# A change to a kernel

A Trainium2 kernel in raw Bass. Each change is traced through the code before it is run; then its result is given, and at the end why.

## The inputs

From the reference program:

~~~python
kernel_name = 'mk_decoder_preln_d2_seqx_r8_73dbb5'
~~~

The reference program's inputs, by name, type and shape:

~~~text
x: float32 [16, 56, 256]
ctx_2048: float32 [16, 1500, 256]
mask_BxSx4224_bf0: bool [16, 56, 528]
L0_attn_W_qkv: float32 [8192, 256]
L0_attn_W_z: float32 [4096, 256]
L0_attn_W_b: float32 [32, 256]
L0_attn_W_a: float32 [32, 256]
L0_attn_conv_w: float32 [8192, 4]
L0_attn_dt_bias: float32 [32]
L0_attn_A_log: float32 [32]
L0_attn_norm_w: float32 [128]
L0_attn_W_out: float32 [256, 4096]
L0_xattn_wq: float32 [256, 256]
L0_xattn_wk: float32 [256, 256]
L0_xattn_wv: float32 [256, 256]
L0_xattn_wo: float32 [256, 256]
L0_ffn_gate_w: float32 [8, 256]
L0_ffn_w1: float32 [8, 512, 256]
L0_ffn_w2: float32 [8, 256, 512]
L0_ffn_w3: float32 [8, 512, 256]
L1_attn_Wq: float32 [256, 256]
L1_attn_bq: float32 [256]
L1_attn_Wk: float32 [128, 256]
L1_attn_bk: float32 [128]
L1_attn_Wv: float32 [128, 256]
L1_attn_bv: float32 [128]
L1_attn_Wo: float32 [256, 256]
L1_attn_bo: float32 [256]
L1_attn_rand_matrix: float32 [8, 16]
L1_xattn_Wq: float32 [256, 2048]
L1_xattn_Wk: float32 [256, 512]
L1_xattn_Wv: float32 [256, 512]
L1_xattn_Wo: float32 [2048, 256]
L1_xattn_q_norm_w: float32 [128]
L1_xattn_k_norm_w: float32 [128]
L1_ffn_W_r: float32 [8, 256]
L1_ffn_b_r: float32 [8]
L1_ffn_W1: float32 [1024, 256]
L1_ffn_b1: float32 [1024]
L1_ffn_W2: float32 [256, 1024]
L1_ffn_b2: float32 [256]
L1_ffn_A1: float32 [8, 8, 256]
L1_ffn_B1: float32 [8, 1024, 8]
L1_ffn_A2: float32 [8, 8, 1024]
L1_ffn_B2: float32 [8, 256, 8]
~~~

## The kernel

This version passes the check below. Parts that the changes do not touch are left out, as marked.

~~~python
from collections import namedtuple
from contextlib import ExitStack
import numpy as np
import concourse.bass as bass
from concourse import mybir
F32 = mybir.dt.float32
F32R = mybir.dt.float32r
ALU = mybir.AluOpType
ACT = mybir.ActivationFunctionType
AX = mybir.AxisListType
BATCH, SEQ, HID = 16, 56, 256
PAIRS = BATCH // 2
PT = 2 * SEQ
TOK = BATCH * SEQ
HALF = TOK // 2
HPAIRS = PAIRS // 2
CC = HID // 128
BANK = 512
SPLIT_TERMS = ((0, 0), (0, 1), (1, 0))
NK, DK, NV, KC = 16, 128, 32, 4
VPK = NV // NK
GROUPS = 4
GK = NK // GROUPS
GV = GK * VPK
SYS = PAIRS * GV
UNITS = PAIRS * GV // 4
BLK = SEQ // 2
CTX, KT = 1500, 125
NKT = CTX // KT
KS = 500
# ... lines 31 to 37 stand in the diff
AF = AD // 2
QKH = AH + AHKV
XH, XKV, XD = 16, 4, 128
XG = XH // XKV
GDN_BATCHES = 3
class Shared:
    pass
def sb(nc, ctx, name, shape, dt=F32):
    return ctx.enter_context(nc.sbuf_tensor(f"{name}_sb", list(shape), dt))
def pb(nc, ctx, name, banks):
    return ctx.enter_context(nc.psum_tensor(name, [128, banks, BANK], F32))
# ... lines 49 to 52 left out
def sems(nc, ctx, tag, names, pairs="", slots=""):
    ctx.callback(nc.all_engine_barrier)
    found = [sem(nc, ctx, f"{tag}_{n}") for n in names.split()]
    found += [[sem(nc, ctx, f"{tag}_{n}{j}") for j in range(2)] for n in pairs.split()]
    found += [[sem(nc, ctx, f"{tag}_{n}{j}") for j in range(ContextValues.SLOTS)] for n in slots.split()]
    return namedtuple("Semaphores", f"{names} {pairs} {slots}")(*found)
def load_constants(nc, k, t):
    with ExitStack() as ctx:
        s = sems(nc, ctx, "init", "loaded filled")
        block = ctx.enter_context(nc.Block())
        @block.sync
        def _(sp):
            sp.dma_start(k.x[:], t["x"].rearrange("(p q) d -> q p d", q=PT)).then_inc(s.loaded, 16)
            sp.dma_start(k.ident[:], t["ident"]).then_inc(s.loaded, 16)
            sp.wait_ge(s.loaded, 32)
        @block.gpsimd
        def _(pool):
            nc.gpsimd.memset(k.ones[:], 1.0).then_inc(s.filled, 1)
            nc.gpsimd.memset(k.minus_half[:], -0.5).then_inc(s.filled, 1)
            nc.gpsimd.memset(k.half[:], 0.5).then_inc(s.filled, 1)
            nc.gpsimd.memset(k.eps6[:], 1e-6).then_inc(s.filled, 1)
            pool.wait_ge(s.filled, 4)
def store_result(nc, k, out):
    with ExitStack() as ctx:
        s = sems(nc, ctx, "end", "stored")
        block = ctx.enter_context(nc.Block())
        @block.sync
        def _(sp):
            sp.dma_start(out.rearrange("(p q) d -> q p d", q=PT), k.x[:]).then_inc(s.stored, 16)
            sp.wait_ge(s.stored, 16)
def layernorm(nc, k, tag, loads, early=(), keep=None):
    with ExitStack() as ctx:
# ... lines 85 to 88 left out
        xn = keep if keep is not None else sb(nc, ctx, f"{tag}_xn", [PT, PAIRS, HID])
        ps = pb(nc, ctx, f"{tag}_ps", 4)
        s = sems(nc, ctx, tag, "loaded stats meanvar var_ready rstd_ready xn_ready turned copied")
        block = ctx.enter_context(nc.Block())
        @block.sync
        def _(sp):
            for dst, src in loads:
                sp.dma_start(dst, src).then_inc(s.loaded, 16)
            for dst, src, landed in early:
                sp.dma_start(dst, src).then_inc(landed, 16)
            sp.wait_ge(s.loaded, 16 * len(loads))
        @block.vector
        def _(dve):
# ... lines 102 to 112 left out
            for b in (1, 3):
                dve.wait_ge(s.turned, b + 1)
                nc.vector.tensor_copy(k.xnT[:, b % CC, (b // CC) * HALF:(b // CC + 1) * HALF],
                                      ps[:, b, 0:HALF]).then_inc(s.copied, 1)
        @block.gpsimd
        def _(pool):
            pool.wait_ge(s.var_ready, 1)
            nc.gpsimd.tensor_tensor(rstd[:], vareps[:], k.minus_half[0:PT, 0:PAIRS], ALU.pow)\
                .then_inc(s.rstd_ready, 1)
        @block.tensor
        def _(pe):
            for b in range(4):
                pe.wait_ge(s.xn_ready, HPAIRS * (b // CC + 1))
                for p in range(HPAIRS):
                    last = nc.tensor.transpose(ps[:, b, p * PT:(p + 1) * PT],
                                               xn[:, (b // CC) * HPAIRS + p, (b % CC) * 128:(b % CC + 1) * 128],
                                               k.ident[0:PT, 0:PT])
                last.then_inc(s.turned, 1)
        @block.scalar
        def _(act):
            for b in (0, 2):
                act.wait_ge(s.turned, b + 1)
                nc.scalar.copy(k.xnT[:, b % CC, (b // CC) * HALF:(b // CC + 1) * HALF],
                               ps[:, b, 0:HALF]).then_inc(s.copied, 1)
def overlap_view(tensor, base, count, width):
    first = tensor[:, base, 0:width]
    return bass.AP(tensor=first.tensor, offset=first.offset, ap=[list(first.ap[0]), [1, count], [1, width]])
def gdn_gates(nc, k, t):
    with ExitStack() as ctx:
        wba = sb(nc, ctx, "gg_wba", [128, CC, 2 * NV])
        rows = sb(nc, ctx, "gg_rows", [PT, 2 * NV])
# ... lines 144 to 154 left out
        ps = pb(nc, ctx, "gg_ps", 1)
        s = sems(nc, ctx, "gg", "product expb onep a_ready absa expa lna rate dt_ready done")
        block = ctx.enter_context(nc.Block())
        psv = ps[0:PT, 0, :].rearrange("q (p n) -> q p n", p=PAIRS)
        @block.tensor
        def _(pe):
            for p in range(PAIRS):
                for c in range(CC):
                    last = nc.tensor.matmul(psv[:, p, :], k.xnT[:, c, p * PT:(p + 1) * PT], wba[:, c, :],
                                            start=(c == 0), stop=(c == CC - 1))
            last.then_inc(s.product, 1)
        @block.scalar
        def _(act):
            act.wait_ge(s.product, 1)
            nc.scalar.activation(exp_b[:], psv[:, :, 0:NV], ACT.Exp, scale=-1.0).then_inc(s.expb, 1)
            nc.scalar.activation(rate[:], rows[:, NV:2 * NV], ACT.Exp).then_inc(s.rate, 1)
            act.wait_ge(s.absa, 1)
            nc.scalar.activation(exp_a[:], absa[:], ACT.Exp, scale=-1.0).then_inc(s.expa, 1)
            act.wait_ge(s.expa, 1)
            nc.scalar.activation(ln_a[:], exp_a[:], ACT.Ln, bias=1.0).then_inc(s.lna, 1)
# ... lines 175 to 206 left out
    block = ctx.enter_context(nc.Block())
# ... lines 208 to 214 left out
    def _(sp):
        for h in range(GK):
            if h >= 2:
                sp.wait_ge(s.conv_done, 4 * (grp * GK + h - 1))
            sp.dma_start(w[:, h % 2, :], t["gdn_w"][grp * GK + h]).then_inc(s.w_in[h % 2], 16)
# ... lines 220 to 352 left out
class ContextValues:
    SLOTS = 3
    def __init__(self, nc, k, t, s, ctx, tag, ps, batch, tiles_before):
        self.nc, self.k, self.t, self.s, self.ps = nc, k, t, s, ps
        self.batch, self.before = batch, tiles_before
# ... lines 358 to 362 left out
    def load(self, act, y):
        if y >= self.SLOTS:
            act.wait_ge(self.s.v_ps, self.before + 2 * (y - self.SLOTS + 1))
        src = self.t["c_ctxT"][self.batch + y // (NKT // 2)]
        lo = y % (NKT // 2) * 2 * KT
        act.dma_start(self.raw[:, y % self.SLOTS], src[:, :, lo:lo + 256]).then_inc(self.s.v_raw[y % self.SLOTS], 16)
# ... lines 369 to 392 left out
def gdn_systems_and_solve(nc, k, t, grp, s, ctx):
# ... lines 394 to 399 left out
    ps = pb(nc, ctx, "gv_ps", 4)
    ps_v = pb(nc, ctx, "gv_psv", 2)
    made = ContextValues(nc, k, t, s, ctx, "gv", ps_v, grp * GDN_BATCHES, grp * (GDN_BATCHES * NKT))
    block = ctx.enter_context(nc.Block())
    flat = lambda x: x.rearrange("m b r c -> m b (r c)")
# ... lines 405 to 412 left out
    def _(sp):
# ... lines 414 to 416 left out
        for part in range(4):
# ... lines 418 to 420 left out
            for half in range(2):
                for b in range(2):
                    r0 = half * SEQ + b * BLK
# ... lines 424 to 437 left out
        for half in range(2):
            for b in range(2):
                r0 = half * SEQ + b * BLK
# ... lines 441 to 549 left out
    ps = pb(nc, ctx, "go_ps", 8)
    Y, R, W, O, T, OUT = (0, 1), (2, 3), 4, 5, 6, 7
    block = ctx.enter_context(nc.Block())
# ... lines 553 to 559 left out
    def _(sp):
        sp.dma_start(wo[:], t["gdn_wo"][grp]).then_inc(s.wo_in, 16)
# ... lines 562 to 712 left out
        k.after = sb(nc, ctx, "after", [PT, PT])
# ... lines 714 to 749 left out
        ps = pb(nc, ctx, "cp_ps", 8)
        s = sems(nc, ctx, "cp", "product even odd padded")
        block = ctx.enter_context(nc.Block())
        @block.gpsimd
        def _(pool):
            nc.gpsimd.memset(k.qP[:, :, :, SEQ:], 0.0).then_inc(s.padded, 1)
            pool.wait_ge(s.padded, 1)
# ... lines 757 to 788 left out
        def _(act):
            for n in range(0, 16, 2):
                evacuate(act, n, nc.scalar.copy, nc.scalar.mul)
        @block.vector
        def _(dve):
            for n in range(1, 16, 2):
                evacuate(dve, n, nc.vector.tensor_copy, nc.vector.tensor_scalar_mul)
def context_softmax(nc, k, t):
    KEYS = CTX + SEQ
    SPAN = KEYS // 4
    NT = NKT + 1
    QT = 4
    LATER = PAIRS - 2
    with ExitStack() as ctx:
# ... lines 803 to 815 left out
        block = ctx.enter_context(nc.Block())
# ... lines 817 to 819 left out
        def _(sp):
            for p in range(2, PAIRS):
                loads = list(context_loads(k, t, p))
                sp.wait_ge(s.scored, p - 1)
                for dst, src, landed in loads[0:2]:
                    sp.dma_start(dst, src).then_inc(landed, 16)
                sp.wait_ge(s.pv, p - 1)
                for dst, src, landed in loads[2:4]:
                    sp.dma_start(dst, src).then_inc(landed, 16)
        @block.tensor
        def _(pe):
            def scores(p, spans):
# ... lines 832 to 834 left out
                for i in spans:
                    lo, hi = i * SPAN, min((i + 1) * SPAN, CTX)
# ... lines 837 to 898 left out
        def copy_probs(eng, copy, p, r, copied):
            tiles = range(r * QT, min(r * QT + QT, NT))
# ... lines 901 to 946 left out
def add_projection(nc, k, tag, w, srcT, chunks, bias=None):
    with ExitStack() as ctx:
        ps = pb(nc, ctx, f"{tag}_ps", 8)
        s = sems(nc, ctx, tag, "product biased added")
        block = ctx.enter_context(nc.Block())
        @block.tensor
        def _(pe):
            for p in range(PAIRS):
                for c in range(chunks):
                    last = nc.tensor.matmul(ps[0:PT, p, 0:HID], srcT[:, c, p * PT:(p + 1) * PT], w[:, c, :],
                                            start=(c == 0), stop=(c == chunks - 1))
                last.then_inc(s.product, 1)
        @block.vector
        def _(dve):
            if bias is not None:
                nc.vector.tensor_tensor(k.x[:], k.x[:], bias.unsqueeze(1).broadcast_to([PT, PAIRS, HID]),
                                        ALU.add).then_inc(s.biased, 1)
                dve.wait_ge(s.biased, 1)
            for p in range(PAIRS):
                dve.wait_ge(s.product, p + 1)
                nc.vector.tensor_tensor(k.x[:, p, :], k.x[:, p, :], ps[0:PT, p, 0:HID], ALU.add)\
                    .then_inc(s.added, 1)
def context_attention(nc, k, t):
    with ExitStack() as ctx:
# ... lines 971 to 976 left out
        k.ca = sems(nc, ctx, "ca", "", pairs="t_in n_in")
        context_projections(nc, k, t)
        context_softmax(nc, k, t)
def route(nc, k, tag, norm_tag, weight, bias, experts=8, loads=(), awaited=None,
          pool_work=None, act_work=None, keep=None):
    N = PAIRS * experts
    with ExitStack() as ctx:
# ... lines 984 to 993 left out
        same = sb(nc, ctx, f"{tag}_same", [PT, N, experts])
        tie = sb(nc, ctx, f"{tag}_tie", [PT, N, experts])
        before = sb(nc, ctx, f"{tag}_before", [PT, N, experts])
# ... lines 997 to 999 left out
        layernorm(nc, k, norm_tag, operands, keep=keep)
        ps = pb(nc, ctx, f"{tag}_ps", 1)
        s = sems(nc, ctx, tag, "product ex chain")
        block = ctx.enter_context(nc.Block())
# ... lines 1004 to 1007 left out
        def _(sp):
            for dst, src, loaded in loads:
                sp.dma_start(dst, src).then_inc(loaded, 16)
            if awaited is not None:
                sp.wait_ge(*awaited)
# ... lines 1013 to 1015 left out
        def _(pe):
            for p in range(PAIRS):
                for c in range(CC):
                    last = nc.tensor.matmul(ps[0:PT, 0, p * experts:(p + 1) * experts],
                                            k.xnT[:, c, p * PT:(p + 1) * PT], w[:, c, :],
                                            start=(c == 0), stop=(c == CC - 1))
            last.then_inc(s.product, 1)
        @block.scalar
        def _(act):
            if act_work is not None:
                act_work(act)
            act.wait_ge(s.chain, 3)
            nc.scalar.activation(ex[:], shifted[:], ACT.Exp).then_inc(s.ex, 1)
        @block.vector
        def _(dve):
            count = [0]
            def wait_all():
                dve.wait_ge(s.chain, count[0])
# ... lines 1034 to 1055 left out
            wait_all()
            step(nc.vector.tensor_tensor(cube(more), over_e(k.prob), over_j(k.prob), ALU.is_gt))
            step(nc.vector.tensor_tensor(cube(same), over_e(k.prob), over_j(k.prob), ALU.is_equal))
            wait_all()
            step(nc.vector.tensor_tensor(cube(tie), cube(same), earlier[:]
                                         .rearrange("q (e j) -> q e j", e=experts).unsqueeze(1)
                                         .broadcast_to([PT, PAIRS, experts, experts]), ALU.mult))
            wait_all()
# ... lines 1064 to 1073 stand in the diff
        over = sb(nc, ctx, "es_over", [128, E0, ECUTS])
        tiles = sb(nc, ctx, "es_tiles", [128, E0])
        before = sb(nc, ctx, "es_before", [128, E0, E0])
        first = sb(nc, ctx, "es_first", [128, E0])
        end = sb(nc, ctx, "es_end", [128, E0])
        place = sb(nc, ctx, "es_place", [PT, PAIRS, E0])
        chosen = sb(nc, ctx, "es_chosen", [PT, 2, PAIRS, E0])
        slotf = sb(nc, ctx, "es_slotf", [PT, 2, PAIRS])
        passed = sb(nc, ctx, "es_passed", [128, ETILES, E0])
        expert = sb(nc, ctx, "es_expert", [128, ETILES])
        rowf = sb(nc, ctx, "es_rowf", [128, ETILES])
        weighed = sb(nc, ctx, "es_weighed", [PT, 2, PAIRS, E0])
# ... lines 1086 to 1098 stand in the diff
            nc.tensor.matmul(count, plan[0:PT, 0:128], picked[:], start=True, stop=False)
            for p in range(PAIRS):
                last = nc.tensor.matmul(count[:, p + 1:, :], k.ones[0:PT, :],
# ... lines 1102 to 1107 stand in the diff
            def step(ins):
                ins.then_inc(s.planned, 1)
                done[0] += 1
            def settled():
                dve.wait_ge(s.planned, done[0])
            nc.vector.memset(picked[:, PAIRS, :], 0.0).then_inc(s.picked, 1)
            nc.vector.tensor_scalar(picked[:, 0:PAIRS, :], k.rank[:], 1.5, None, ALU.is_lt).then_inc(s.picked, 2)
            for m in range(2):
# ... lines 1116 to 1121 left out
            dve.wait_ge(s.counted, 1)
# ... lines 1123 to 1141 left out
            nc.vector.tensor_copy(k.slots[:], slotf[:]).then_inc(s.slots, 1)
# ... lines 1143 to 1148 left out
            settled()
            step(nc.vector.tensor_scalar(rowf[:], expert[:], float(E0 - 1), 128.0, ALU.min, ALU.mult))
            settled()
            nc.vector.tensor_scalar(k.rows[:], rowf[:], PART, None, ALU.add).then_inc(s.rows, 1)
            step(nc.vector.tensor_tensor(total[:], wraw[:, 0, :], wraw[:, 1, :], ALU.add))
            settled()
            step(nc.vector.reciprocal(rtotal[:], total[:]))
            settled()
# ... lines 1157 to 1262 stand in the diff
                    nc.vector.tensor_copy(flat(xT[:, i % 2]), pt[:, i % 2, 0:HID]).then_inc(s.xT, 1)
                i = n - 1
                if 0 <= i < ETILES:
                    dve.wait_ge(s.gated, i + 1)
                    dve.wait_ge(s.upped, 2 * i + 2)
                    if i >= 2:
                        dve.wait_ge(s.downed, i - 1)
                    nc.vector.tensor_tensor(flat(hid[:, i % 2]), gate[:, i % 2, :], up[:, i % 2 * 2 + 1, :],
# ... lines 1271 to 1296 stand in the diff
        k.prob = sb(nc, ctx, "rs_prob", [PT, PAIRS, E0])
        k.rank = sb(nc, ctx, "rs_rank", [PT, PAIRS, E0])
        k.wchoice = sb(nc, ctx, "rs_wchoice", [PT, 2, PAIRS])
# ... lines 1300 to 1317 stand in the diff
    PI = float(np.float32(np.pi))
    TWO_PI_HI = 6.28125
    TWO_PI_LO = 2 * np.pi - TWO_PI_HI
    with ExitStack() as ctx:
        w = sb(nc, ctx, "fp_w", [128, CC, 512])
        brow = sb(nc, ctx, "fp_brow", [PT, 512])
        cos = sb(nc, ctx, "fp_cos", [PT, AD])
# ... lines 1325 to 1341 left out
        ps = pb(nc, ctx, "fp_ps", 8)
        made = ContextValues(nc, k, t, k.fv, ctx, "fp", ps[:, 2:4], GROUPS * GDN_BATCHES, 0)
        s = sems(nc, ctx, "fp", "loaded product biased chain ssqm norm rnorm turned copied feat argued ready sined")
        block = ctx.enter_context(nc.Block())
        by_pair = lambda x, p: x[:, p * QKH:(p + 1) * QKH, :].rearrange("q h d -> q (h d)")
        @block.sync
        def _(sp):
            for dst, name in ((k.wo, "f_wo"), (k.bo, "f_bo")):
                sp.dma_start(dst[:], t[name]).then_inc(s.loaded, 16)
            made.load_weights(sp)
            sp.wait_ge(s.loaded, 32)
        @block.tensor
        def _(pe):
# ... lines 1355 to 1364 left out
            for turn in range(PAIRS + 1):
                if turn < PAIRS:
                    if turn >= 2:
                        pe.wait_ge(s.copied, turn - 1)
# ... lines 1369 to 1372 left out
                    last.then_inc(s.turned, 1)
# ... lines 1374 to 1376 left out
                pe.wait_ge(s.copied, p + 1)
# ... lines 1378 to 1384 left out
        def _(act):
# ... lines 1386 to 1391 left out
            for p in range(PAIRS):
                act.wait_ge(s.turned, p + 1)
                if p >= 2:
                    act.wait_ge(s.feat, p - 1)
                nc.scalar.copy(rotT[:, p % 2, :], ps[:, p % 2, 0:3 * PT]).then_inc(s.copied, 1)
# ... lines 1397 to 1400 left out
        def _(dve):
            count = [0]
            def step(ins):
                ins.then_inc(s.chain, 1)
                count[0] += 1
                dve.wait_ge(s.chain, count[0])
# ... lines 1407 to 1442 left out
def feature_mix(nc, k, t):
    QN, KN = AH * AD, AHKV * AD
    with ExitStack() as ctx:
# ... lines 1446 to 1450 left out
        ps = pb(nc, ctx, "fm_ps", 4)
        ps_v = pb(nc, ctx, "fm_psv", 2)
        FIRST = GROUPS * GDN_BATCHES + 1
        TILES = (BATCH - FIRST) * NKT
        made = ContextValues(nc, k, t, k.fv, ctx, "fm", ps_v, FIRST, NKT)
        s = sems(nc, ctx, "fm", "prod scored prod2 mixed out back turned copied")
        block = ctx.enter_context(nc.Block())
        @block.gpsimd
        def _(pool):
            for p in range(PAIRS):
                if p >= 2:
                    pool.wait_ge(s.scored, p - 1)
                feat = k.feat[:, p * QKH:(p + 1) * QKH, :]
                nc.gpsimd.tensor_tensor(prod[:, p % 2], feat[:, 0:AH, :].unsqueeze(2)
                                        .broadcast_to([PT, AH, AHKV, AD]),
                                        feat[:, AH:, :].unsqueeze(1).broadcast_to([PT, AH, AHKV, AD]),
                                        ALU.mult).then_inc(s.prod, 1)
# ... lines 1468 to 1480 left out
        def _(sp):
            made.load_weights(sp)
            for p in range(PAIRS):
                sp.wait_ge(s.mixed, p + 1)
                for e in range(2):
                    sp.dma_start(k.scratch_f[2 * p + e].rearrange("h t d -> t h d"),
                                 mixed[e * SEQ:(e + 1) * SEQ, p]).then_inc(s.out, 16)
            sp.wait_ge(s.out, 16 * BATCH)
            flat = k.scratch_f.rearrange("b h t d -> (b h t d)").rearrange("(p q n) -> q p n", q=PT, n=HID)
            sp.dma_start(again[:], flat).then_inc(s.back, 16)
# ... lines 1491 to 1503 left out
        def _(act):
            for y in range(made.SLOTS):
                made.load(act, y)
            for x in range(TILES):
                made.evict(act, x, TILES)
            made.finish(act, TILES)
            for b in range(4):
                act.wait_ge(s.turned, b + 1)
                nc.scalar.mul(k.oT[:, b % CC, (b // CC) * HALF:(b // CC + 1) * HALF], ps[:, b, 0:HALF],
                              2.0 / AD).then_inc(s.copied, 1)
def feature_attention(nc, k, t):
    with ExitStack() as ctx:
# ... lines 1516 to 1520 left out
        k.scratch_f = nc.dram_tensor("scratch_f", [BATCH, AH, SEQ, AD], F32, kind="Internal").ap()
# ... lines 1522 to 1532 left out
def grouped_queries(nc, k, t, pre):
    QUADS = PAIRS * XKV
    with ExitStack() as ctx:
# ... lines 1536 to 1546 left out
        ps = pb(nc, ctx, "gq_ps", 4)
        pt = pb(nc, ctx, "gq_pt", 2)
        s = sems(nc, ctx, "gq", "product squared ssq mean rms normed turned weight copied")
        out = [sem(nc, ctx, f"gq_out{j}") for j in range(2)]
        block = ctx.enter_context(nc.Block())
        quad = lambda x: x.rearrange("q (v n) -> q v n", v=4)
        @block.sync
        def _(sp):
            sp.dma_start(k.raw[:], t["x_ctxT"][0]).then_inc(pre.raw_in, 16)
            sp.dma_start(wraw[:], t["x_wk"]).then_inc(pre.w_in, 16)
            sp.wait_ge(pre.split, 2)
            sp.dma_start(k.raw[:], t["x_ctxT"][1]).then_inc(pre.raw_in, 16)
            for p in range(PAIRS):
                sp.wait_ge(s.copied, XKV * (p + 1))
                sp.dma_start(k.scratch_q[p], qT[:, p % 2]).then_inc(out[p % 2], 16)
            for j in range(2):
                sp.wait_ge(out[j], 16 * (PAIRS // 2))
# ... lines 1564 to 1584 left out
        def _(act):
            act.wait_ge(s.weight, 1)
            for u in range(QUADS + 2):
# ... lines 1588 to 1596 left out
                if v >= 0:
                    p, g = v // XKV, v % XKV
                    act.wait_ge(s.turned, v + 1)
                    if p >= 2:
                        act.wait_ge(out[p % 2], 16 * (p // 2))
                    nc.scalar.mul(qT[:, p % 2, :, g * 4:(g + 1) * 4, :].rearrange("d j h n -> d h j n"),
                                  pt[:, v % 2, 0:4 * PT].rearrange("d (h j n) -> d h j n", h=4, j=2), nws[:]).then_inc(s.copied, 1)
# ... lines 1604 to 1615 left out
        def _(dve):
            nc.vector.scalar_tensor_tensor(out=nws[:], in0=nw[:, 0:1], scalar=float(XD) ** -0.5, in1=nw[:, 1:2],
                                           op0=ALU.mult, op1=ALU.mult).then_inc(s.weight, 1)
            for u in range(QUADS):
# ... lines 1620 to 1632 left out
                if u >= 2:
                    dve.wait_ge(s.turned, u - 1)
# ... lines 1635 to 1637 left out
def grouped_softmax(nc, k, t, pre):
    HP = XH // 2
    TILES = [2, 2, 2, 2, 2, 2, 0, 0]
    FIRST = [sum(TILES[:h]) for h in range(HP + 1)]
    QT = 4
    PV = 2 * QT
    PIECES = NKT // QT
    ROUNDS = NKT // QT
    with ExitStack() as ctx:
# ... lines 1647 to 1668 left out
        s = sems(nc, ctx, "gx", "scored negmax exped rtotal probn pv stored projected added "
                 "k_ps k_sq k_ssq k_mean k_rms k_normed wo_in q_in q_high q_split k_high k_low", pairs="val_in")
        turned = [sem(nc, ctx, f"gx_turned{j}") for j in range(2)]
        copied = [sem(nc, ctx, f"gx_copied{j}") for j in range(2)]
        block = ctx.enter_context(nc.Block())
# ... lines 1674 to 1676 left out
        def plan(first, last):
            tasks, n = [], 0
            def turn(kind, e, x):
                nonlocal n
                tasks.append((kind, e, x, n % 2, n // 2))
                n += 1
# ... lines 1683 to 1686 left out
            for e in range(2 * HP):
                j, h = e // HP % 2, e % HP
                making = not (last and j == 1)
                made = list(range(FIRST[h - 1], FIRST[h])) if making and h else []
                tiles = list(range(FIRST[h], FIRST[h + 1])) if making else []
# ... lines 1692 to 1700 left out
                for tile in made:
                    if tile % QT == QT - 1 and not (last and tile // QT > 0):
                        tasks.append(("split", e, tile // QT, None, None))
                if e % 2 and (e > 1 or not first):
                    tasks.append(("late_values", e - 3, 0, 0, copies))
                if old:
                    turn("turn_probs", e - 1, ROUNDS - 1)
                tasks.append(("norm", e, 0, None, None))
                if h % 2 and not (last and j == 1 and h == HP - 1):
                    tasks.append(("low_keys", e, (h // 2 + 1) % XKV, None, None))
                if h == 0 and not (last and j == 1):
# ... lines 1712 to 1722 stand in the diff
                    tasks.append(("high_keys", e, (h // 2 + 1) % XKV, None, so_far()))
                if e == 1 and not first:
                    tasks.append(("project", -1, 0, None, None))
            return tasks
        def ending():
            tasks = [("turn_probs", -1, r, r % 2, r // 2) for r in range(ROUNDS)]
            uses = ((ROUNDS + 1) // 2, ROUNDS // 2)
            return tasks + [("early_values", -2, 0, (ROUNDS - 1) % 2, uses),
                            ("late_values", -2, 0, (ROUNDS - 1) % 2, uses), ("project", -1, 0, None, None)]
        def pairs(eng, task):
# ... lines 1733 to 1754 left out
        def _(sp):
            def load(n):
                sp.wait_ge(pre.split, 2 * n)
                sp.dma_start(k.raw[:], t["x_ctxT"][n]).then_inc(pre.raw_in, 16)
# ... lines 1759 to 1791 left out
        def _(pe):
            def make_keys(slot, count, tile, pieces, fresh=False):
                if tile % QT == 0:
                    pe.wait_ge(pre.split, 2 * pieces)
                if not fresh:
                    pe.wait_ge(s.k_normed, count - 1)
                lo = tile % QT * KT
# ... lines 1799 to 1803 left out
            def turn_keys(tile, count, bank, use):
                pe.wait_ge(s.k_normed, count + 1)
                pe.wait_ge(copied[bank], use)
# ... lines 1807 to 1809 left out
                last.then_inc(turned[bank], 1)
            def task(i, kind, e, n, bank, use):
# ... lines 1812 to 1825 left out
                elif kind == "turn_keys":
                    slot, count = key_tile(i, e, n)
                    turn_keys(n, count, bank, use)
                elif kind == "make_keys":
                    slot, count = key_tile(i, e, n)
                    pn = PIECES * (j + 1) + n // QT
                    make_keys(pn % 2, count, n, 2 * PIECES * i + pn + 1)
                elif kind == "turn_probs":
                    if n == 0:
                        pe.wait_ge(s.probn, step + 1)
                    pe.wait_ge(copied[bank], use)
# ... lines 1837 to 2009 left out
def lora_slots(nc, k, a1):
    ER = E1 * R1
    with ExitStack() as ctx:
        chosen = sb(nc, ctx, "ls_chosen", [PT, 2, PAIRS, E1])
        z = sb(nc, ctx, "ls_z", [PT, 2, PAIRS, 128])
        ps = pb(nc, ctx, "ls_ps", 1)
        pt = pb(nc, ctx, "ls_pt", 4)
        s = sems(nc, ctx, "ls", "product onehot chosen weight scaled zeroed masked turned copied low summed")
        block = ctx.enter_context(nc.Block())
        psv = ps[0:PT, 0, :].rearrange("q (p n) -> q p n", p=PAIRS)
        @block.gpsimd
        def _(pool):
            nc.gpsimd.memset(z[:], 0.0).then_inc(s.zeroed, 1)
# ... lines 2023 to 2037 left out
        def _(act):
            for n in range(4):
                act.wait_ge(s.turned, n + 1)
                nc.scalar.copy(k.zs[:, 0, n // 2, (n % 2) * HALF:(n % 2 + 1) * HALF], pt[:, n, 0:HALF])\
                    .then_inc(s.copied, 1)
# ... lines 2043 to 2069 left out
def lora_mlp(nc, k, w1s, b1xs, b1, w2a2, b2x, b2):
    FT = F1 // 128
    ER = E1 * R1
    with ExitStack() as ctx:
# ... lines 2074 to 2077 left out
        up = pb(nc, ctx, "lm_up", 4)
        down = pb(nc, ctx, "lm_down", 2)
        pt = pb(nc, ctx, "lm_pt", 2)
        s = sems(nc, ctx, "lm", "upped differed based changed first_gelued gelued downed weighed parted zeroed summed turned copied last added")
        block = ctx.enter_context(nc.Block())
# ... lines 2083 to 2086 left out
        def _(pool):
            nc.gpsimd.memset(z2[:], 0.0).then_inc(s.zeroed, 1)
# ... lines 2089 to 2147 left out
        def _(dve):
# ... lines 2149 to 2163 left out
            for n in range(2 * PAIRS):
                p, m = n // 2, n % 2
                dve.wait_ge(s.downed, n + 1)
# ... lines 2167 to 2180 left out
            for p in range(PAIRS):
                dve.wait_ge(s.last, p + 1)
                nc.vector.tensor_tensor(k.x[:, p, :], k.x[:, p, :], up[0:PT, p % 4, 0:HID], ALU.add)\
                    .then_inc(s.added, 1)
def routed_lora(nc, k, t):
    with ExitStack() as ctx:
# ... lines 2187 to 2195 left out
        ER, FT = E1 * R1, F1 // 128
# ... lines 2197 to 2205 left out
        s = sems(nc, ctx, "rl", "loaded high low")
# ... lines 2207 to 2209 left out
        def high_parts(act):
            for parts, src in to_split:
                if src is w1:
                    act.wait_ge(s.loaded, 16 * len(operands))
                nc.scalar.copy(parts[:, 0], src[:]).then_inc(s.high, 1)
# ... lines 2215 to 2219 left out
        route(nc, k, "r1", "ln5", t["r1_w"], t["r1_b"], loads=[(dst[:], t[name], s.loaded) for dst, name in operands],
              awaited=(s.loaded, 16 * len(operands)), pool_work=low_parts,
              act_work=high_parts)
# ... lines 2223 to 2229 left out
        k.ident = sb(nc, ctx, "ident", [128, 128])
# ... lines 2231 to 2241 left out
def lay_out(**inputs):
# ... lines 2243 to 2246 left out
    def rows(v, n):
# ... lines 2248 to 2253 left out
    for h in range(NK):
        r0 = [qd + h * DK, h * DK, 2 * qd + 2 * h * DK, 2 * qd + (2 * h + 1) * DK]
# ... lines 2256 to 2265 left out
    same = (r // SEQ) == (c // SEQ)
# ... lines 2267 to 2274 left out
    nat[:, 0:KT] = a["ctx_2048"].reshape(BATCH, NKT, KT, HID).transpose(0, 2, 1, 3)
    o["c_ctx"] = nat
    for n in "qkvo":
        o[f"c_w{n}"] = chunked(a[f"L0_xattn_w{n}"])
    o["r0_w"] = chunked(a["L0_ffn_gate_w"])
    e = np.arange(E0)
    o["earlier"] = rows((e[None, :] < e[:, None]).astype(np.float32).reshape(-1), PT)
    w1, w2, w3 = a["L0_ffn_w1"], a["L0_ffn_w2"], a["L0_ffn_w3"]
# ... lines 2283 to 2291 stand in the diff
    o["f_b"] = rows(np.concatenate([a["L1_attn_bq"], a["L1_attn_bk"], a["L1_attn_bv"]]), PT)
    o["f_wo"] = chunked(a["L1_attn_Wo"])
    o["f_bo"] = rows(a["L1_attn_bo"], PT)
    inv = (1.0 / np.float32(10000.0) ** (np.arange(0, AD, 2, dtype=np.float32) / AD)).astype(np.float32)
    ang = np.arange(SEQ, dtype=np.float32)[:, None] * inv[None, :]
    ang = np.concatenate([ang, ang], axis=1)
    sign = np.where(np.arange(AD) < AF, -1.0, 1.0).astype(np.float32)
# ... lines 2299 to 2332 left out
~~~

## The check

Each version is built for the chip and then run in the instruction-level simulator with its race detector on. The run must end, and the outputs must be finite and agree with the reference within bounds. A version can fail by a data race, a semaphore race, a deadlock, NaN or inf, wrong values, a read of memory that it has not written, or a refusal by the build. The simulator fills memory that was never written with NaN and refuses most reads of bytes that still belong to an earlier tile.

## Change 1, to the kernel above

~~~diff
--- before.py
+++ after.py
@@ -31,7 +31,7 @@
 NKS = CTX // KS
 E0, F0 = 8, 512
 ECUTS = TOK // 128
-ETILES, WSLOTS = 2 * ECUTS + E0 - 1, 4
+ETILES, WSLOTS, EROW = 2 * ECUTS + E0 - 1, 4, HID + 1
 E1, R1, F1 = 8, 8, 1024
 LSCALE = 2.0
 AH, AHKV, AD = 16, 8, 16
@@ -1064,10 +1064,12 @@
             step(nc.vector.tensor_tensor(before[:], more[:], tie[:], ALU.add))
             wait_all()
             step(nc.vector.tensor_reduce(k.rank[:].rearrange("q p e -> q (p e)"), before[:], AX.X, ALU.add))
-def expert_slots(nc, k, t, s, plan):
+def routed_experts(nc, k, t, s, plan):
     CUTS, AT = plan[:, 128:128 + ECUTS], plan[:, 128 + ECUTS:128 + ECUTS + ETILES]
     EARLIER = plan[:, 128 + ECUTS + ETILES:128 + ECUTS + ETILES + E0 * E0]
-    PART = plan[:, 128 + ECUTS + ETILES + E0 * E0:]
+    PART = plan[:, 128 + ECUTS + ETILES + E0 * E0:128 + ECUTS + ETILES + E0 * E0 + 1]
+    FT = F0 // 128
+    W13 = CC * F0
     with ExitStack() as ctx:
         picked = sb(nc, ctx, "es_picked", [PT, PAIRS + 1, E0])
         onehot = sb(nc, ctx, "es_onehot", [PT, 2, PAIRS, E0])
@@ -1086,13 +1088,43 @@
         wraw = sb(nc, ctx, "es_wraw", [PT, 2, PAIRS])
         total = sb(nc, ctx, "es_total", [PT, PAIRS])
         rtotal = sb(nc, ctx, "es_rtotal", [PT, PAIRS])
-        ps = pb(nc, ctx, "es_ps", 1)
-        count = ps[:, 0, 0:(PAIRS + 1) * E0].rearrange("q (p e) -> q p e", e=E0)
+        xr = sb(nc, ctx, "et_xr", [128, ETILES, EROW])
+        xT = sb(nc, ctx, "et_xT", [128, 2, CC, 128])
+        gate = sb(nc, ctx, "et_gate", [128, 2, FT * 128])
+        hid = sb(nc, ctx, "et_hid", [128, 2, FT, 128])
+        home = sb(nc, ctx, "et_home", [128, ETILES], mybir.dt.uint32)
+        res = sb(nc, ctx, "et_res", [128, 3, HID])
+        got = sb(nc, ctx, "et_got", [PT, 2, PAIRS, HID])
+        up = pb(nc, ctx, "et_up", 4)
+        pt = pb(nc, ctx, "et_pt", 2)
+        down = pb(nc, ctx, "et_down", 2)
+        count = pt[:, 0, 0:(PAIRS + 1) * E0].rearrange("q (p e) -> q p e", e=E0)
         w_in = (s.w_in0, s.w_in1, s.w_in2, s.w_in3)
+        x_in = (s.x_in0, s.x_in1, s.x_in2, s.x_in3)
+        got_in = (s.got0, s.got1, s.got2, s.got3)
+        res_out = (s.res_out0, s.res_out1, s.res_out2)
         block = ctx.enter_context(nc.Block())
+        w13 = [[k.we[:, j, m * W13:(m + 1) * W13].rearrange("c (k n) -> c k n", k=CC) for m in range(2)]
+               for j in range(WSLOTS)]
+        w2 = [k.we[:, j, 2 * W13:].rearrange("c (k n) -> c k n", k=FT) for j in range(WSLOTS)]
+        flat = lambda x: x.rearrange("q f n -> q (f n)")
+        GROUPS_X = (0, 3, 9, 15, ETILES)
+        def group_of(i):
+            return sum(i >= g for g in GROUPS_X[1:])
         @block.sync
         def _(sp):
-            sp.wait_ge(s.cleared, 16)
+            sp.wait_ge(s.scattered, 32 * PAIRS)
+            for g in range(4):
+                lo, hi = GROUPS_X[g], GROUPS_X[g + 1]
+                sp.dma_start(xr[:, lo:hi, :], k.slot_rows[lo * 128:hi * 128].rearrange("(i q) d -> q i d", q=128))\
+                    .then_inc(x_in[g], 16)
+            for j in range(3):
+                sp.wait_ge(res_out[j], 16 * (ETILES // 3))
+            rows = k.result_rows[0:2 * TOK].rearrange("(m p q) d -> m p q d", m=2, q=PT)
+            for g in range(4):
+                for m in range(2):
+                    sp.dma_start(got[:, m, 2 * g:2 * g + 2, :], rows[m, 2 * g:2 * g + 2].rearrange("p q d -> q p d"))\
+                        .then_inc(got_in[g], 16)
         @block.tensor
         def _(pe):
             pe.wait_ge(s.picked, 3)
@@ -1102,6 +1134,53 @@
                                         picked[:, p, :].unsqueeze(1).broadcast_to([PT, PAIRS - p, E0]),
                                         start=False, stop=(p == PAIRS - 1))
             last.then_inc(s.counted, 1)
+            for n in range(ETILES + 2):
+                i = n
+                if i < ETILES:
+                    pe.wait_ge(x_in[group_of(i)], 16)
+                    if i >= 2:
+                        pe.wait_ge(s.xT, i - 1)
+                    for c in range(CC):
+                        last = nc.tensor.transpose(pt[:, i % 2, c * 128:(c + 1) * 128],
+                                                   xr[:, i, c * 128:(c + 1) * 128], k.ident[:])
+                    last.then_inc(s.turned, 1)
+                i = n - 1
+                if 0 <= i < ETILES:
+                    pe.wait_ge(s.xT, i + 1)
+                    pe.wait_ge(w_in[i % WSLOTS], 16 * (i // WSLOTS) + 16)
+                    if i >= 2:
+                        pe.wait_ge(s.hidden, i - 1)
+                    for m in range(2):
+                        for f in range(FT):
+                            for c in range(CC):
+                                last = nc.tensor.matmul(up[:, i % 2 * 2 + m, f * 128:(f + 1) * 128],
+                                                        w13[i % WSLOTS][m][:, c, f * 128:(f + 1) * 128],
+                                                        xT[:, i % 2, c, :], start=(c == 0), stop=(c == CC - 1))
+                        last.then_inc(s.upped, 1)
+                i = n - 2
+                if 0 <= i < ETILES:
+                    pe.wait_ge(s.hidden, i + 1)
+                    if i >= 2:
+                        pe.wait_ge(s.evicted, i - 1)
+                    for f in range(FT):
+                        last = nc.tensor.matmul(down[:, i % 2, 0:HID], hid[:, i % 2, f, :], w2[i % WSLOTS][:, f, :],
+                                                start=(f == 0), stop=(f == FT - 1))
+                    last.then_inc(s.downed, 1)
+        @block.scalar
+        def _(act):
+            for n in range(ETILES + 1):
+                i = n
+                if i < ETILES:
+                    act.wait_ge(s.upped, 2 * i + 1)
+                    if i >= 2:
+                        act.wait_ge(s.hidden, i - 1)
+                    nc.scalar.activation(gate[:, i % 2, :], up[:, i % 2 * 2, :], ACT.Silu).then_inc(s.gated, 1)
+                i = n - 1
+                if 0 <= i < ETILES:
+                    act.wait_ge(s.downed, i + 1)
+                    if i >= 3:
+                        act.wait_ge(res_out[i % 3], 16 * (i // 3))
+                    nc.scalar.copy(res[:, i % 3, :], down[:, i % 2, 0:HID]).then_inc(s.evicted, 1)
         @block.vector
         def _(dve):
             done = [0]
@@ -1157,106 +1236,11 @@
             step(nc.vector.tensor_tensor(k.wchoice[:], wraw[:], rtotal[:].unsqueeze(1)
                                          .broadcast_to([PT, 2, PAIRS]), ALU.mult))
             settled()
-        @block.gpsimd
-        def _(pool):
-            pool.wait_ge(s.cleared, 16)
-            pool.wait_ge(s.slots, 1)
-            for m in range(2):
-                for p in range(PAIRS):
-                    nc.gpsimd.indirect_dma_start(k.slot_rows, bass.IndirectOffsetOnAxis(k.slots[:, m, p:p + 1], 0),
-                                                 k.xn[:, p, :], None).then_inc(s.scattered, 16)
-            pool.wait_ge(s.rows, 1)
-            for i in range(WSLOTS):
-                nc.gpsimd.indirect_dma_start(k.we[:, i, :], None, t["s_w"],
-                                             bass.IndirectOffsetOnAxis(k.rows[:, i:i + 1], 0)).then_inc(w_in[i], 16)
-            pool.wait_ge(s.scattered, 32 * PAIRS)
-def expert_tiles(nc, k, t, s):
-    FT = F0 // 128
-    W13 = CC * F0
-    with ExitStack() as ctx:
-        xr = sb(nc, ctx, "et_xr", [128, 3, HID])
-        xT = sb(nc, ctx, "et_xT", [128, 2, CC, 128])
-        gate = sb(nc, ctx, "et_gate", [128, 2, FT * 128])
-        hid = sb(nc, ctx, "et_hid", [128, 2, FT, 128])
-        res = sb(nc, ctx, "et_res", [128, 2, HID])
-        got = sb(nc, ctx, "et_got", [PT, PAIRS, 2, HID])
-        up = pb(nc, ctx, "et_up", 4)
-        pt = pb(nc, ctx, "et_pt", 2)
-        down = pb(nc, ctx, "et_down", 2)
-        w_in, x_in = (s.w_in0, s.w_in1, s.w_in2, s.w_in3), (s.x_in0, s.x_in1, s.x_in2)
-        got_in = (s.got0, s.got1, s.got2, s.got3, s.got4, s.got5, s.got6, s.got7)
-        block = ctx.enter_context(nc.Block())
-        w13 = [[k.we[:, j, m * W13:(m + 1) * W13].rearrange("c (k n) -> c k n", k=CC) for m in range(2)]
-               for j in range(WSLOTS)]
-        w2 = [k.we[:, j, 2 * W13:].rearrange("c (k n) -> c k n", k=FT) for j in range(WSLOTS)]
-        flat = lambda x: x.rearrange("q f n -> q (f n)")
-        @block.sync
-        def _(sp):
-            def load(i):
-                if i >= 3:
-                    sp.wait_ge(s.turned, i - 2)
-                sp.dma_start(xr[:, i % 3, :], k.slot_rows[i * 128:(i + 1) * 128]).then_inc(x_in[i % 3], 16)
-            for i in range(3):
-                load(i)
-            for i in range(ETILES):
-                if i + 3 < ETILES:
-                    load(i + 3)
-                sp.wait_ge(s.evicted, i + 1)
-                sp.dma_start(k.result_rows[i * 128:(i + 1) * 128], res[:, i % 2, :]).then_inc(s.res_out[i % 2], 16)
-        @block.tensor
-        def _(pe):
-            for n in range(ETILES + 2):
-                i = n
-                if i < ETILES:
-                    pe.wait_ge(x_in[i % 3], 16 * (i // 3) + 16)
-                    if i >= 2:
-                        pe.wait_ge(s.xT, i - 1)
-                    for c in range(CC):
-                        last = nc.tensor.transpose(pt[:, i % 2, c * 128:(c + 1) * 128],
-                                                   xr[:, i % 3, c * 128:(c + 1) * 128], k.ident[:])
-                    last.then_inc(s.turned, 1)
-                i = n - 1
-                if 0 <= i < ETILES:
-                    pe.wait_ge(s.xT, i + 1)
-                    pe.wait_ge(w_in[i % WSLOTS], 16 * (i // WSLOTS) + 16)
-                    if i >= 2:
-                        pe.wait_ge(s.hidden, i - 1)
-                    for m in range(2):
-                        for f in range(FT):
-                            for c in range(CC):
-                                last = nc.tensor.matmul(up[:, i % 2 * 2 + m, f * 128:(f + 1) * 128],
-                                                        w13[i % WSLOTS][m][:, c, f * 128:(f + 1) * 128],
-                                                        xT[:, i % 2, c, :], start=(c == 0), stop=(c == CC - 1))
-                        last.then_inc(s.upped, 1)
-                i = n - 2
-                if 0 <= i < ETILES:
-                    pe.wait_ge(s.hidden, i + 1)
-                    if i >= 2:
-                        pe.wait_ge(s.evicted, i - 1)
-                    for f in range(FT):
-                        last = nc.tensor.matmul(down[:, i % 2, 0:HID], hid[:, i % 2, f, :], w2[i % WSLOTS][:, f, :],
-                                                start=(f == 0), stop=(f == FT - 1))
-                    last.then_inc(s.downed, 1)
-        @block.scalar
-        def _(act):
             for n in range(ETILES + 1):
                 i = n
                 if i < ETILES:
-                    act.wait_ge(s.upped, 2 * i + 1)
-                    if i >= 2:
-                        act.wait_ge(s.hidden, i - 1)
-                    nc.scalar.activation(gate[:, i % 2, :], up[:, i % 2 * 2, :], ACT.Silu).then_inc(s.gated, 1)
-                i = n - 1
-                if 0 <= i < ETILES:
-                    act.wait_ge(s.downed, i + 1)
-                    if i >= 2:
-                        act.wait_ge(s.res_out[i % 2], 16 * (i // 2))
-                    nc.scalar.copy(res[:, i % 2, :], down[:, i % 2, 0:HID]).then_inc(s.evicted, 1)
-        @block.vector
-        def _(dve):
-            for n in range(ETILES + 1):
-                i = n
-                if i < ETILES:
+                    dve.wait_ge(x_in[group_of(i)], 16)
+                    nc.vector.tensor_copy(home[:, i:i + 1], xr[:, i, HID:HID + 1]).then_inc(s.home, 1)
                     dve.wait_ge(s.turned, i + 1)
                     if i >= 2:
                         dve.wait_ge(s.upped, 2 * (i - 1))
@@ -1271,26 +1255,39 @@
                                             ALU.mult).then_inc(s.hidden, 1)
             for p in range(PAIRS):
                 for m in range(2):
-                    dve.wait_ge(got_in[p], 32)
+                    dve.wait_ge(got_in[p // 2], 32)
                     if m:
                         dve.wait_ge(s.added, 2 * p + 1)
-                    nc.vector.scalar_tensor_tensor(out=k.x[:, p, :], in0=got[:, p, m, :],
+                    nc.vector.scalar_tensor_tensor(out=k.x[:, p, :], in0=got[:, m, p, :],
                                                    scalar=k.wchoice[:, m, p:p + 1], in1=k.x[:, p, :],
                                                    op0=ALU.mult, op1=ALU.add).then_inc(s.added, 1)
         @block.gpsimd
         def _(pool):
-            for i in range(WSLOTS, ETILES):
-                pool.wait_ge(s.downed, i - WSLOTS + 1)
+            def weights(i):
                 nc.gpsimd.indirect_dma_start(k.we[:, i % WSLOTS, :], None, t["s_w"],
                                              bass.IndirectOffsetOnAxis(k.rows[:, i:i + 1], 0))\
                     .then_inc(w_in[i % WSLOTS], 16)
-            for j in range(2):
-                pool.wait_ge(s.res_out[j], 16 * ((ETILES + 1 - j) // 2))
-            for p in range(PAIRS):
-                for m in range(2):
-                    nc.gpsimd.indirect_dma_start(got[:, p, m, :], None, k.result_rows,
-                                                 bass.IndirectOffsetOnAxis(k.slots[:, m, p:p + 1], 0))\
-                        .then_inc(got_in[p], 16)
+            pool.wait_ge(s.cleared, 16)
+            pool.wait_ge(s.slots, 1)
+            for n in range(2 * PAIRS):
+                m, p = n // PAIRS, n % PAIRS
+                nc.gpsimd.indirect_dma_start(k.slot_rows, bass.IndirectOffsetOnAxis(k.slots[:, m, p:p + 1], 0),
+                                             k.xn[:, m, p, :], None).then_inc(s.scattered, 16)
+                if n == 6:
+                    pool.wait_ge(s.rows, 1)
+                    weights(0)
+                if n == 10:
+                    weights(1)
+            for i in range(2, WSLOTS):
+                weights(i)
+            for i in range(ETILES):
+                if i + WSLOTS < ETILES:
+                    pool.wait_ge(s.downed, i + 1)
+                    weights(i + WSLOTS)
+                pool.wait_ge(s.evicted, i + 1)
+                pool.wait_ge(s.home, i + 1)
+                nc.gpsimd.indirect_dma_start(k.result_rows, bass.IndirectOffsetOnAxis(home[:, i:i + 1], 0),
+                                             res[:, i % 3, :], None).then_inc(res_out[i % 3], 16)
 def routed_swiglu(nc, k, t):
     with ExitStack() as ctx:
         k.t = t
@@ -1300,18 +1297,23 @@
         k.slots = sb(nc, ctx, "rs_slots", [PT, 2, PAIRS], mybir.dt.uint32)
         k.rows = sb(nc, ctx, "rs_rows", [128, ETILES], mybir.dt.uint32)
         plan = sb(nc, ctx, "rs_plan", [128, t["s_plan"].shape[1]])
-        k.xn = sb(nc, ctx, "rs_xn", [PT, PAIRS, HID])
+        k.xn = sb(nc, ctx, "rs_xn", [PT, 2, PAIRS, EROW])
         k.we = sb(nc, ctx, "rs_we", [128, WSLOTS, 2 * CC * F0 + F0 // 128 * HID])
-        k.slot_rows = nc.dram_tensor("slot_rows", [ETILES * 128, HID], F32, kind="Internal").ap()
-        k.result_rows = nc.dram_tensor("result_rows", [ETILES * 128, HID], F32, kind="Internal").ap()
-        s = sems(nc, ctx, "rs", "cleared plan_in picked counted planned slots rows scattered turned xT upped gated hidden "
-                 "downed evicted added w_in0 w_in1 w_in2 w_in3 x_in0 x_in1 x_in2 "
-                 "got0 got1 got2 got3 got4 got5 got6 got7", pairs="res_out")
-        route(nc, k, "r0", "ln2", t["r0_w"], None, keep=k.xn,
+        k.slot_rows = nc.dram_tensor("slot_rows", [ETILES * 128, EROW], F32, kind="Internal").ap()
+        k.result_rows = nc.dram_tensor("result_rows", [2 * TOK + ETILES * 128, HID], F32, kind="Internal").ap()
+        s = sems(nc, ctx, "rs", "cleared plan_in copied picked counted planned slots rows scattered home turned xT upped gated "
+                 "hidden downed evicted added w_in0 w_in1 w_in2 w_in3 x_in0 x_in1 x_in2 x_in3 got0 got1 got2 got3 "
+                 "res_out0 res_out1 res_out2")
+        ids = plan[0:PT, t["s_plan"].shape[1] - 2 * PAIRS:].rearrange("q (m p) -> q m p", m=2)
+        def second_copy(act):
+            nc.scalar.copy(k.xn[:, 1, :, 0:HID], k.xn[:, 0, :, 0:HID]).then_inc(s.copied, 1)
+            act.wait_ge(s.plan_in, 16)
+            nc.scalar.copy(k.xn[:, :, :, HID], ids).then_inc(s.copied, 1)
+            act.wait_ge(s.copied, 2)
+        route(nc, k, "r0", "ln2", t["r0_w"], None, keep=k.xn[:, 0, :, 0:HID], act_work=second_copy,
               loads=[(plan[:], t["s_plan"], s.plan_in), (k.slot_rows, t["s_empty"], s.cleared)],
               awaited=(s.plan_in, 16))
-        expert_slots(nc, k, t, s, plan)
-        expert_tiles(nc, k, t, s)
+        routed_experts(nc, k, t, s, plan)
 def feature_products(nc, k, t):
     NH = PAIRS * QKH
     MAGIC = 1.5 * 2.0 ** 23
@@ -1712,11 +1714,12 @@
                     tasks.append(("halve_queries", e, 0, None, None))
                 if e % 2 == 0 and old:
                     tasks.append(("early_values", e - 2, 0, (n - 1) % 2, so_far()))
-                for tile in made:
-                    turn("turn_keys", e, tile)
-                for tile in tiles:
-                    tasks.append(("make_keys", e, tile, None, None))
-                    tasks.append(("square_keys", e, tile, None, None))
+                for x in range(max(len(made), len(tiles))):
+                    if x < len(tiles):
+                        tasks.append(("make_keys", e, tiles[x], None, None))
+                        tasks.append(("square_keys", e, tiles[x], None, None))
+                    if x < len(made):
+                        turn("turn_keys", e, made[x])
                 for tile in tiles:
                     tasks.append(("sum_keys", e, tile, None, None))
                 if h % 2 == 0 and not (last and j == 1 and h == HP - 2):
@@ -2283,9 +2286,12 @@
     row = np.concatenate([128.0 * np.arange(ECUTS), np.arange(ETILES) + 0.5, (e[None, :] < e[:, None]).reshape(-1)])
     after = np.zeros((128, 128))
     after[0:PT, 0:PT] = np.arange(PT)[:, None] < np.arange(PT)[None, :]
-    o["s_plan"] = f(np.concatenate([after, np.broadcast_to(row, (128, row.size)), np.arange(128)[:, None]],
+    o["s_plan"] = f(np.concatenate([after, np.broadcast_to(row, (128, row.size)), np.arange(128)[:, None],
+                                    np.arange(2 * PAIRS)[None, :] * PT + np.arange(128)[:, None]],
                                    axis=1).astype(np.float32))
-    o["s_empty"] = np.zeros((ETILES * 128, HID), np.float32)
+    empty = np.zeros((ETILES * 128, EROW), np.float32)
+    empty[:, HID] = 2 * TOK + np.arange(ETILES * 128)
+    o["s_empty"] = empty
     o["s_w"] = f(np.concatenate([np.concatenate([chunked(w1[i]).reshape(128, -1), chunked(w3[i]).reshape(128, -1),
                                            chunked(w2[i]).reshape(128, -1)], axis=1) for i in range(E0)]))
     o["f_w"] = chunked(np.concatenate([a["L1_attn_Wq"], a["L1_attn_Wk"], a["L1_attn_Wv"]]))
~~~

### Trace

1. The hunks in order. Constants add `EROW = HID + 1` = 257; ETILES is 2*7+8-1 = 21. `expert_slots` and `expert_tiles` merge into `routed_experts`, with PART cut to one column. `es_ps` goes; `up` (4 banks), `pt` (2) and `down` (2) come, and `count` becomes a view of pt bank 0. xr grows to 21 tiles of 257, res to three slots, and `home` is new. SP loads xr in four groups and later loads `got`. PE and ACT get the tile loops. DVE gains the `home` copy. Pool scatters, fetches weights and scatters results by `home`. `routed_swiglu` reshapes xn, slot_rows and result_rows and adds `second_copy`. `plan` in `grouped_softmax` interleaves make_keys and turn_keys. `s_plan` and `s_empty` widen.

2. Plan columns. The widths are 128 + (7 + 21 + 64) + 1 + 16 = 237. CUTS is 128:135, AT 135:156, EARLIER 156:220, PART 220:221, ids 221:237. Without the new end, PART would be 17 wide; the slice keeps it `[128, 1]`. Column n of ids holds n*112 + q, and `"q (m p) -> q m p"` gives (m*8+p)*112 + q.

3. `second_copy`. It reads `k.xn[:, 0, :, 0:HID]` after `layernorm` has returned through its barrier. It writes copy 1, waits `s.plan_in` 16, then writes column 256 of both copies. Out `k.xn[:, :, :, HID]` and ids are both [112, 2, 8], both SBUF fp32, legal for ACT. `s.copied` reaches 2 and ACT waits for 2. Are all bytes of the scattered rows written? Copy 0's columns 0:256 come from layernorm, copy 1's from the first copy, column 256 from the second: all 257. SP issues the plan load without waiting on ACT, so no cycle forms. `keep` is now a sliced AP; the printed use `xn[:, index, lo:hi]` slices an AP as `psv[:, p, :]` does elsewhere. The writing lines 102-112 are left out.

4. PSUM. 4 + 2 + 2 = 8 banks of 2 KiB fill the memory exactly, provided no other tensor is live; route's own `ps` sits in its closed context. `count` takes 72 columns, within the bank.

5. Could PE's first transpose into pt bank 0 overwrite `count` while DVE still reads it? PE waits only `x_in[0]` 16 before it. That load is issued by SP after `s.scattered` 256; scatters are issued after `s.slots` 1; and `s.slots` is raised by the copy of `slotf`. The slots come from place and expert offsets, which must consume the counts, so those reads precede the increment. Lines 1123-1141 and 1143-1148 are left out; the later printed work uses `expert`, `wraw` and `total`, not `count`. On the printed lines the chain DVE, Pool, DMA, SP, DMA, PE orders it. The matmuls into `count` end before `s.counted`, on the same PE.

6. The clearing of slot_rows. SP no longer waits `s.cleared`; Pool does, before any scatter. SP's read waits 256 = 16 scatters * 16, the full total, so no partial count can stand in for completion. The DMA page of the Trainium skill says only the full increment means that all data landed, and this wait is full. Rows are 257 wide on both sides: slot_rows, s_empty, and `k.xn[:, m, p, :]`.

7. xr groups. GROUPS_X is (0, 3, 9, 15, 21). group_of(0)=0, (2)=0, (3)=1, (9)=2, (20)=3. Each x_in receives one DMA and its wait is 16. For g=0 the source is rows 0:384 as [128, 3, 257], matching `xr[:, 0:3, :]`; the last is rows 1920:2688. Every slot row was written by s_empty, so no NaN enters.

8. `home`. DVE waits the group, copies fp32 to uint32 per column and raises `s.home`. Filled rows give 0..1791, empty rows 1792 + index, at most 4479; result_rows has 4480 rows. The DMA page warns about repeated destination indices: filled ids are distinct by (m, p, q), and empty ids by row, so none repeats. Concurrent result scatters hit disjoint rows.

9. Result slots. ACT for i=3 waits `res_out[0]` 16, meaning tile 0's scatter; i=10 waits `res_out[1]` 48 (tiles 1, 4, 7); i=20 waits `res_out[2]` 96. Within one semaphore the next scatter is not issued until that wait lets the copy raise `evicted`, so counts never mix. SP waits 16*7 = 112 on each, the exact totals.

10. Does the Pool loop lock? At i=0 it waits downed 1, fetches weight 4 into slot 0, then waits evicted 1 and home 1. PE reaches downed 1 at n=2 with weights 0 and 1. PE's up for tile 4 needs w_in[0] 32, issued after downed 1. Slot 0 is overwritten only after tile 0's down matmul. For i=17..20 no fetch occurs, only evicted and home. ACT at tile 3 needs Pool's scatter 0, which needs downed 1, evicted 1 and home 1, all earlier. DVE's home copy precedes `turned` in the same trip. No cycle appears.

11. Weights(0) are issued after scatter n=6 following `s.rows` 1. DVE raises rows after slots with no wait on Pool between them in the printed lines. `k.rows` is complete by then, so weights 1 to 3 need no further wait.

12. `got`. SP issues two DMAs per group, and DVE waits 32 on `got_in[p // 2]`: p=0,1 use 0; p=7 uses 3. Rows `(m p q)` match the ids, and 0:1792 are all written if each choice has a unique slot, which the old slot scheme supplied. `got[:, m, p, :]` matches the new layout.

13. Space. xr is 21,588 bytes per partition, xn 16,448, we 49,152, got 16,384, the rest of et about 13 KiB, and es small; this part is near 120 KiB. Persistent sizes are partly unseen, so the full total cannot be formed.

14. Interleaved keys. For h=1 the old order is turn 0, turn 1, make 2, square 2, make 3, square 3; now it is make 2, square 2, turn 0, make 3, square 3, turn 1. Turn numbering is unchanged, so banks, uses and `so_far()` agree. make_keys of count 2 waits `k_normed` 1, count 3 waits 2: weaker than what turn 0 and 1 need (1, 2), no stronger. For h=6 tiles is empty and two turns run; for h=0 only makes run.

15. Could make_keys 4 stall on `pre.split`? In each step of the list any split task precedes both `make_keys` and `turn_keys`, and the move changes only the order of those two, so it adds no reversed wait on `pre.split`. Whether square_keys writes a buffer that turn_keys still reads lies in left-out lines; the printed names keep k_sq and k_normed apart as semaphores only. This remains open, without evidence of a fault.

16. Weighing: every printed count, shape and index closes. The riskiest new access is the transpose over `count` in pt bank 0, closed by `sp.wait_ge(s.scattered, 32 * PAIRS)` behind `pool.wait_ge(s.slots, 1)`. Residual doubt sits in the key reordering and the unseen layernorm lines. The forecast is a pass.

Verdict before the run: it passes the check (chance of passing: 83 in 100).

### Result

The version passed the check. It also gave the right result on a Trainium2 chip.

## Why change 1 passed

A near version failed with a data race:

~~~text
RaceCondition: Single-core race (core 0)
WRITE(result_rows) without proper synchronization with prior op WRITE(result_rows) that updates rs_res_out1 to 16, but this WRITE only waited on rs_res_out1 >= 0 since its last clear or decrement (64 increments before that are not counted). Both are SDMA packets (numbered per (queue, engine) ring, over the whole run, in the order their producers registered them): prior is packet #23 on SWDGE queue 0 (qPoolDynamic) engine 10; current is packet #27 on SWDGE queue 0 (qPoolDynamic) engine 10: same ring (engine 10), but no packet from #23 up to (not including) #27 carries DMB or WB, and a bit on th [cut]
[cut]
~~~

From that version to this one:

~~~diff
--- before.py
+++ after.py
@@ -1301,5 +1301,5 @@
         k.we = sb(nc, ctx, "rs_we", [128, WSLOTS, 2 * CC * F0 + F0 // 128 * HID])
         k.slot_rows = nc.dram_tensor("slot_rows", [ETILES * 128, EROW], F32, kind="Internal").ap()
-        k.result_rows = nc.dram_tensor("result_rows", [2 * TOK + 128, HID], F32, kind="Internal").ap()
+        k.result_rows = nc.dram_tensor("result_rows", [2 * TOK + ETILES * 128, HID], F32, kind="Internal").ap()
         s = sems(nc, ctx, "rs", "cleared plan_in copied picked counted planned slots rows scattered home turned xT upped gated "
                  "hidden downed evicted added w_in0 w_in1 w_in2 w_in3 x_in0 x_in1 x_in2 x_in3 got0 got1 got2 got3 "
@@ -2291,5 +2291,5 @@
                                    axis=1).astype(np.float32))
     empty = np.zeros((ETILES * 128, EROW), np.float32)
-    empty[:, HID] = 2 * TOK + np.arange(ETILES * 128) % 128
+    empty[:, HID] = 2 * TOK + np.arange(ETILES * 128)
     o["s_empty"] = empty
     o["s_w"] = f(np.concatenate([np.concatenate([chunked(w1[i]).reshape(128, -1), chunked(w3[i]).reshape(128, -1),
~~~

The likeliest place to break was the result scatter. Up to three run at once, because ACT waits `res_out[i % 3]` only from tile 3, and Pool itself waits on no `res_out` before it issues one. They are safe only if no row repeats across tiles. Filled slots carry `(m*8+p)*112+q`, below 1792. Empty slots carry `empty[:, HID] = 2 * TOK + np.arange(ETILES * 128)`, 1792 to 4479, one row per slot, inside the 4480 rows of `result_rows`.

The near version used `np.arange(ETILES * 128) % 128` and only 128 spare rows. Empty slots at the same partition of different tiles then share a row. The message shows this: two `WRITE(result_rows)` packets, #23 and #27, on one ring, the later having waited only on `rs_res_out1 >= 0`. The prior one, raising it to 16, is tile 1's scatter; the later is likely tile 2's or 3's, since tile 4's needs `res_out[1]` 16 first.

The rule is in the message and the DMA page alike: one ring does not order two writes, the completion semaphore does. SP reads back only `k.result_rows[0:2 * TOK]`, so the shared rows were never read; no chip run of the near version is shown.

The trace in hindsight. Step 8 decided it: "empty ids by row, so none repeats", and concurrent scatters hit disjoint rows; 4479 and 4480 recount correctly.

Step 14 is false in "weaker than what turn 0 and 1 need (1, 2)": the waits it gives, 1 and 2, equal those.

Step 16 ranked the transpose over `count` as riskiest; the near run points to the result scatter instead.

Steps 5, 12 and 15 rested partly on left-out lines: the reads of `count`, the slot computation and the key buffers. For this build and input the pass settles the open doubts of steps 13 and 15, space and key reordering.

To carry over. When scatters that may be in flight together write by index, check that indices, padding rows included, are unique across all of those DMAs and not just within one; otherwise a completion wait or an explicit Pool drain must separate them.
